# A change to a kernel

A Trainium2 kernel in raw Bass. Each change is traced through the code before it is run; then its result is given, and at the end why.

## The inputs

From the reference program:

~~~python
kernel_name = 'mk_decoder_postln_d2_seqx_r4_0cd960'
~~~

The reference program's inputs, by name, type and shape:

~~~text
x: float32 [8, 256, 512]
ctx_2048: float32 [8, 256, 512]
mask_Bx1x2048_fk1: float32 [8, 1, 512]
L0_attn_q_out: float32 [512, 512]
L0_attn_k_out: float32 [512, 512]
L0_attn_v_out: float32 [512, 512]
L0_attn_w_out: float32 [512, 512]
L0_xattn_Wq: float32 [256, 256]
L0_xattn_bq: float32 [256]
L0_xattn_Wk: float32 [256, 256]
L0_xattn_bk: float32 [256]
L0_xattn_Wv: float32 [256, 256]
L0_xattn_bv: float32 [256]
L0_ffn_W_router: float32 [512, 8]
L0_ffn_W_gate: float32 [512, 1376]
L0_ffn_W_up: float32 [512, 1376]
L0_ffn_W_down: float32 [1376, 512]
L0_ffn_sA_gate: float32 [512, 8]
L0_ffn_sB_gate: float32 [8, 1376]
L0_ffn_sA_up: float32 [512, 8]
L0_ffn_sB_up: float32 [8, 1376]
L0_ffn_sA_down: float32 [1376, 8]
L0_ffn_sB_down: float32 [8, 512]
L0_ffn_A_gate: float32 [8, 512, 8]
L0_ffn_B_gate: float32 [8, 8, 1376]
L0_ffn_A_up: float32 [8, 512, 8]
L0_ffn_B_up: float32 [8, 8, 1376]
L0_ffn_A_down: float32 [8, 1376, 8]
L0_ffn_B_down: float32 [8, 8, 512]
L0_ffn_expert_bias: float32 [8]
L1_attn_W_dq: float32 [512, 128]
L1_attn_W_uq: float32 [128, 512]
L1_attn_q_ln_g: float32 [128]
L1_attn_q_ln_b: float32 [128]
L1_attn_W_dkv: float32 [512, 128]
L1_attn_W_ukv: float32 [128, 1024]
L1_attn_kv_ln_g: float32 [128]
L1_attn_kv_ln_b: float32 [128]
L1_attn_W_o: float32 [512, 512]
L1_xattn_Wq: float32 [512, 2048]
L1_xattn_Wk: float32 [512, 512]
L1_xattn_Wv: float32 [512, 512]
L1_xattn_Wo: float32 [2048, 512]
L1_xattn_q_norm_w: float32 [128]
L1_xattn_k_norm_w: float32 [128]
L1_ffn_router_w: float32 [512, 8]
L1_ffn_gate_w: float32 [8, 512, 512]
L1_ffn_up_w: float32 [8, 512, 512]
L1_ffn_down_w: float32 [8, 512, 512]
L1_ffn_shared_gate_w: float32 [512, 512]
L1_ffn_shared_up_w: float32 [512, 512]
L1_ffn_shared_down_w: float32 [512, 512]
~~~

## The kernel

This version passes the check below. Parts that the changes do not touch are left out, as marked.

~~~python
from contextlib import ExitStack
import concourse.bass as bass
from concourse import mybir
F32 = mybir.dt.float32
BF16 = mybir.dt.bfloat16
F32R = mybir.dt.float32r
ALU = mybir.AluOpType
ACT = mybir.ActivationFunctionType
AX = mybir.AxisListType
P = 128
B = 8
T = 256
# ... lines 13 to 22 left out
        self.base, self.per, self.at, self.first = base, [0] * 8, {}, first
        for use, bank in turn:
            self.at[use] = (bank, self.per[bank])
            self.per[bank] += 1
        self.after = [n + turns * per for n, per in zip(base, self.per)]
# ... lines 28 to 37 left out
        self.after, self.now = self.last.after, self.loop
# ... lines 39 to 55 left out
def high_part_act(act, out, x):
    return act.copy(out.bitcast(F32R), x)
def subtract(engine, out, x, part):
    return engine.tensor_tensor(out.bitcast(F32R), x, part, ALU.subtract)
def split_matmul(pe, out, stationary, moving, start, stop, **more):
    pairs = [(0, 0), (0, 1), (1, 0)]
    for k, (a, b) in enumerate(pairs):
# ... lines 63 to 193 left out
def self_attention(core, name, x_src, x_dst, weights, latent):
# ... lines 195 to 216 left out
    with ExitStack() as ctx:
# ... lines 218 to 291 left out
        def _(pool):
            if latent:
# ... lines 294 to 297 left out
                for j, key in enumerate(("q_g", "kv_g")):
                    pool.dma_start(gamma[:, j:j + 1], weights[key].rearrange("(p a) -> p a", a=1)).then_inc(weights_loaded, 16)
                for j, key in enumerate(("q_b", "kv_b")):
# ... lines 301 to 316 left out
        def _(act):
            for key, w in {**whole_w, "o": w_o}.items():
                act.dma_start(w[:, :, :], weights[key].rearrange("(c p) n -> p c n", p=P)).then_inc(loaded[key], 16)
            def take_xT(turn, u, own):
                for j in range(2):
                    use = f"xT{j}.{u}"
                    wait_full(act, use, turn)
                    act.copy(xT[:, 2 * j:2 * j + 2, :], psum[uses.bank(use)][:, :].rearrange("p (c t) -> p c t", c=2))\
# ... lines 325 to 338 left out
            def sequence(turn, u, following):
# ... lines 340 to 345 left out
                for j in range(TT):
                    use = f"v{j}.{u}"
                    wait_full(act, use, turn)
                    act.copy(v[:, j, :], psum[uses.bank(use)][:, :]).then_inc(free[uses.bank(use)], 1)
# ... lines 350 to 361 left out
                def spread_out(c):
# ... lines 363 to 366 left out
                    act.copy(spread[:, c % 2, :], psum[uses.bank(use)][:, 0:T]).then_inc(free[uses.bank(use)], 1)
# ... lines 368 to 566 left out
                        ins = pe.matmul(bank[:, :], core.ident_bf[:, :], core.causal[:, :, :], start=False, stop=True)
                    else:
                        h = 4 * c + 2 * (k - 1)
                        pe.matmul(bank[:, :], qT[:, c, P:T], k_of_head[:, h:h + 2, :], start=True, stop=False)
                        ins = pe.matmul(bank[:, :].rearrange("p (h s) -> p h s", h=2)[:, :, P:T], core.ident_bf[:, :],
                                        core.causal[:, 0:2, :], start=False, stop=True)
                    done(ins, use)
                def transposes(n):
                    use, c, k = f"T{n}.{u}", n // 3, n % 3
                    wait_bank(pe, use, turn)
                    wait_free(pe, f"S{n}.{u}", turn)
                    for j in range(4):
                        ins = pe.transpose(psum[uses.bank(use)][:, j * P:(j + 1) * P],
                                           probs[:, n % 3, j * P:(j + 1) * P], core.ident[:, :])
                    done(ins, use)
                def context(c):
                    use = f"R{c}.{u}"
                    wait_bank(pe, use, turn)
                    pe.wait_ge(inverse_spread, b * 4 + (c + 1))
                    for t in range(TT):
                        ins = pe.transpose(psum[uses.bank(use)][:, t * P:(t + 1) * P],
                                           inverse_rows[:, c % 2, 4 * t:4 * t + 4, :].rearrange("p h d -> p (h d)"),
                                           core.ident[:, :])
                    done(ins, use)
                    use = f"O{c}.{u}"
                    wait_bank(pe, use, turn)
                    for k in (1, 2):
                        wait_free(pe, f"T{3 * c + k}.{u}", turn)
                    for i in range(4):
                        pe.matmul(psum[uses.bank(use)][DH * i:DH * i + DH, 0:T], v[:, 0, (4 * c + i) * DH:(4 * c + i + 1) * DH],
                                  probsT[:, c % 2, i, 0:T], start=True, stop=False)
                    for i in range(4):
                        ins = pe.matmul(psum[uses.bank(use)][DH * i:DH * i + DH, P:T], v[:, 1, (4 * c + i) * DH:(4 * c + i + 1) * DH],
                                        probsT[:, c % 2, i, T:3 * P], start=False, stop=True)
                    done(ins, use)
                for n in range(UNITS + LAG + 1):
                    if n < UNITS:
                        scores(n)
                    if LAG <= n < UNITS + LAG:
                        transposes(n - LAG)
                    m = n - LAG - 1
                    if m >= 0 and m % 3 == 2:
                        context(m // 3)
                    if n == FRONT_AT and following:
                        transpose_x(*following)
                if latent and following:
                    low_product(*following)
                for t in range(TT):
                    use = f"y{t}.{u}"
                    wait_bank(pe, use, turn)
                    if latent:
                        pe.wait_ge(loaded["o"], 16)
                        if t == 0:
                            wait_free(pe, f"O3.{u}", turn)
                    else:
                        wait_split("o")
                    for c in range(4):
                        if latent:
                            ins = pe.matmul(psum[uses.bank(use)][:, :], ctxT[:, c, t * P:(t + 1) * P], w_o[:, c, :],
                                            start=c == 0, stop=c == 3)
                            continue
                        if t == 0 and c >= 2:
                            pe.wait_ge(ctx_steps, b * 8 + (2 * c + 2))
                        ins = split_matmul(pe, psum[uses.bank(use)][:, :], [part[:, c, t * P:(t + 1) * P] for part in (ctx_high, ctx_rest)],
                                           (high_w["o"][:, c, :], rest_w["o"][:, c, :]), start=c == 0, stop=c == 3)
                    done(ins, use)
                if latent and following:
                    transpose_low(*following)
            uses.walk(pe, front, sequence)
SIZE = T
CH = SIZE // H
POS = D
PT = POS // P
PARTS = 3
PAIRS = [(0, 0), (0, 1), (1, 0), (0, 2), (1, 1), (2, 0)]
MASK_ROW = CH * len(PAIRS)
MAX_ROW = MASK_ROW + len(PAIRS)
ROWS = MAX_ROW + PARTS
SCALE = float(CH) ** -0.5
NEG = 1e6
# ... lines 647 to 656 stand in the diff
STACKED_MASK = 48
STACKED_MAX = 51
STACKED_ROWS = 53
def xattn_schedule(has_prev, own, has_next, has_second):
    steps = []
    def add(step):
        there = {"''": has_prev, "'": has_next, "+": has_second}
        for end in ("''", "'", "+"):
            if step[0].endswith(end):
                if there[end]:
                    steps.append(step)
                return
        if own:
            steps.append(step)
    for q in range(SLOTS + 4):
        if q < SLOTS:
            n = (q + UNIT_LEAD) // 2
            if q % 2 == 0:
                add(("exp", q))
# ... lines 676 to 690 stand in the diff
                add((kind + "'", (q - at) // 16 - 2))
        for step, at in ((("stats''", 0), 10), (("inverse''", 1), 18), (("stats''", 1), 49),
                         (("normalise''", 0), 57), (("inverse", 0), 50)):
            if q == at:
                add(step)
        for n in range(UNITS_IN_TAIL):
            if q == SLOTS + n:
                add(("score'", UNIT_LEAD // 2 + n))
        if q >= 5 and (q - 5) % 4 == 0:
            add(("context", (q - 5) // 4))
    return steps
def cross_attention_masked(core, name, x_src, ctx_src, x_dst, mask, mask_cols, weights):
    nc = core.nc
    def listed(tag, steps, ring):
        out = []
        for kind, n in steps:
            if kind in ("score", "score'"):
                out.append((f"{tag}{kind}{n}", (0, 2)[ring[0] % 2]))
                ring[0] += 1
            elif kind == "exp":
                out.append((f"{tag}exp{n}", (4, 5, 7)[n % 3]))
            elif kind in ("shift", "shift'", "project+", "values'"):
                out.append((f"{tag}{kind}{n}", (0, 2)[ring[0] % 2]))
                ring[0] += 1
            elif kind == "context" and n % 4 == 0:
                out.append((f"{tag}context{n // 4}", 6))
        return out
    first, lead, start, middle, without, last, end = (xattn_schedule(*there) for there in (
        (False, False, False, True), (False, False, True, True), (False, True, True, True), (True, True, True, True),
        (True, True, True, False), (True, True, False, False), (True, False, False, False)))
    ring = [0]
    before = BankUses(core.uses, listed("a", first, ring) + listed("b", lead, ring), 1)
    opening = BankUses(before.after, listed("0", start, ring) + listed("1", middle, ring), 1)
    looped = BankUses(opening.after, listed("0", middle, ring) + listed("1", middle, ring), TURNS - 2)
    ending = BankUses(looped.after, listed("0", without, ring) + listed("1", last, ring), 1)
    core.uses = ending.after
    full, free, psum = core.bank_full, core.bank_free, core.psum
    with ExitStack() as ctx:
        core.ctx_stage = ctx
        def sb(tag, shape, dtype=F32):
            return ctx.enter_context(nc.sbuf_tensor(f"{name}_{tag}", shape, dtype))
        def sem(tag):
            return core.semaphore(f"{name}_{tag}")
        def lasting_sem(tag):
            return core.ctx.enter_context(nc.semaphore(f"{name}_{tag}"))
        x = sb("x", [P, 2, TT, POS])
        z = sb("z", [P, 2, TT, POS])
        stats = sb("stats", [P, TT, 6])
        moments = sb("moments", [P, TT, 2])
        vareps = sb("vareps", [P, TT])
        rstd = sb("rstd", [P, TT])
        context = sb("context", [P, 2, TT, POS])
        target_mask = sb("target_mask", [P, 2, POS])
        out_mask = sb("out_mask", [P, 2, POS])
        source_mask = sb("source_mask", [P, B, PT])
        mask_rows = sb("mask_rows", [B, POS])
        mask_whole = sb("mask_whole", [B, 2, POS])
        mask_parts = sb("mask_parts", [B, 2, 2, POS])
        w_q = sb("w_q", [P, TT, SIZE])
        w_k = sb("w_k", [P, TT, SIZE])
        w_v = sb("w_v", [P, TT, SIZE])
        b_q = sb("b_q", [P, TT])
        b_k = sb("b_k", [P, TT])
        b_v = sb("b_v", [P, 2, SIZE])
        whole = sb("whole", [P, 2, TT, POS])
        parts = sb("parts", [P, 2, 2, TT, POS])
        stacked = [[sb(f"stacked_{w}{u}", [P, H // 2, POS]) for u in range(2)] for w in "qk"]
        v_biased = sb("v_biased", [P, 2, 2, SIZE])
        v = sb("v", [P, 2, PT, H, 2 * CH])
        minus_max = sb("minus_max", [P, 2, 4, PT])
        max_parts = sb("max_parts", [P, PT, 2, 2, 2])
        max_rows = sb("max_rows", [8, 2, POS])
        probs = sb("probs", [P, 8, POS])
        heads_out = sb("heads_out", [P, 2, POS])
        heads = sb("heads", [P, 2, POS])
        sums = sb("sums", [FOLD, 2, P])
        inverse = sb("inverse", [FOLD, 2, P])
        inverse_rows = sb("inverse_rows", [P, 2, POS])
        parts_dram = nc.dram_tensor(f"{name}_parts_dram", (2, 2, 2, SIZE, POS), F32).ap()
        mask_dram = nc.dram_tensor(f"{name}_mask_parts_dram", (2, B, len(STACKED_PAIRS), POS), F32).ap()
# ... lines 771 to 836 left out
        def _(sp):
# ... lines 838 to 852 left out
            def stack(b, u, part):
                for w in (1, 0):
                    for half in range(2):
                        for j, pair in enumerate(STACKED_PAIRS):
# ... lines 857 to 878 left out
            for w in range(2):
                for j, pair in enumerate(STACKED_PAIRS):
# ... lines 881 to 922 left out
                pool.memset(v[:, u, :, :, CH:2 * CH], 0.0).then_inc(cleared, 1)
                pool.wait_ge(cleared, 5 + 2 * u)
                pool.memset(v[:, u, :, :, CH:CH + 1], 1.0).then_inc(cleared, 1)
            def take_low(b, n):
                w, m = n // 2, n % 2
                pool.wait_ge(high_ready, b * 4 + (n + 1))
                subtract(pool, parts[:, w, 1, m, :], whole[:, w, m, :], parts[:, w, 0, m, :]).then_inc(low_ready, 1)
            def combine(b, u, n, loads):
                s = (b * 2 + n) * (COMBINE_STEPS // 2)
                pool.wait_ge(heads_read[n], b * 16 + 16)
                pool.wait_ge(inverse_loaded[n], b * 16 + 16)
                pool.tensor_tensor(heads[:, n, :], heads[:, n, :], inverse_rows[:, n, :], ALU.mult).then_inc(combine_steps, 1)
                pool.wait_ge(combine_steps, s + 1)
                pool.wait_ge(z_loaded[u], loads * 32)
                pool.tensor_tensor(heads[:, n, :], heads[:, n, :], out_mask[:, u, :], ALU.mult).then_inc(combine_steps, 1)
                pool.wait_ge(combine_steps, s + 2)
                pool.tensor_tensor(z[:, u, n, :], heads[:, n, :], z[:, u, n, :], ALU.add).then_inc(combine_steps, 1)
            def send_shift(b, u, n):
                pool.wait_ge(shift_copied, b * 4 + (n + 1))
                pool.sem_inc(pool_waited, 1)
                for half in range(2):
                    row = HALF * half + STACKED_MAX
                    pool.dma_start(stacked[0][u][row:row + 2, 2 * n:2 * n + 2, :],
                                   max_rows[4 * half:4 * half + 4, n % 2, :]).then_inc(shift_ready[n % 2], 16)
            def send_inverse(b, u, n):
                pool.wait_ge(inverted, b * 2 + (n + 1))
                pool.sem_inc(pool_waited, 1)
                pool.dma_start(inverse_dram[u, n].rearrange("h (k f) -> (h k) f", f=P), inverse[:, n, :]).then_inc(inverse_written[n], 16)
            def spread_inverse(b, u, n):
                pool.wait_ge(inverse_written[n], b * 16 + 16)
                pool.sem_inc(pool_waited, 1)
                pool.dma_start(inverse_rows[:, n, :], inverse_dram[u, n].unsqueeze(1).broadcast_to([H // 2, CH, POS]))\
                    .then_inc(inverse_loaded[n], 16)
            def run(steps, at, b, u):
                prev, own, second = ("stats''", 1) in steps, ("exp", 0) in steps, ("project+", 0) in steps
                following = ("values'", 0) in steps
                if own:
                    send_shift(b, u, 2)
                if prev:
                    send_inverse(b - 1, 1 - u, 1)
                    spread_inverse(b - 1, 1 - u, 1)
                    combine(b - 1, 1 - u, 1, at.loads(-1))
                if own:
                    send_shift(b, u, 3)
                if second:
                    for n in range(3):
                        take_low(b + 2, n)
                if following:
                    send_shift(b + 1, 1 - u, 0)
                if prev:
                    pool.wait_ge(moved, b * NORM_STEPS)
                    pool.tensor_tensor(rstd[:, :], vareps[:, :], core.minus_half[:, 0:TT], ALU.pow).then_inc(rstd_ready, 1)
                if own:
                    send_inverse(b, u, 0)
                if second:
                    take_low(b + 2, 3)
                if own:
                    spread_inverse(b, u, 0)
                if following:
                    send_shift(b + 1, 1 - u, 1)
                if own:
                    combine(b, u, 0, at.loads(0))
            every_sequence(pool, run)
        @block.scalar
        def _(act):
            act.dma_start(b_q[:, :], weights["bq"]).then_inc(constants_loaded, 16)
            act.dma_start(b_k[:, :], weights["bk"]).then_inc(constants_loaded, 16)
            act.dma_start(b_v[:, :, :], weights["bv"].rearrange("(a b n) -> a b n", a=1, b=1).broadcast_to([P, 2, SIZE]))\
                .then_inc(constants_loaded, 16)
            act.dma_start(source_mask[:, :, :], mask_cols).then_inc(constants_loaded, 16)
            act.wait_ge(constants_loaded, CONSTANTS)
            def run(steps, at, b, u):
                for kind, n in steps:
                    if kind == "exp":
                        if n >= 8:
                            c, s = divmod((n - 8) // 4, PT)
                            if s == PT - 1:
                                at.wait_full(act, f"context{c}")
                            else:
                                act.wait_ge(context_done, b * (4 * (PT - 1)) + (c * (PT - 1) + s + 1))
# ... lines 1003 to 1011 stand in the diff
                        act.sem_inc(shift_copied, 1)
                    if kind == "round+":
                        w, m = n // 2, n % 2
                        act.wait_ge(whole_ready, (b + 2) * 4 + (n + 1))
                        high_part_act(act, parts[:, w, 0, m, :], whole[:, w, m, :]).then_inc(high_ready, 1)
                    if kind == "mask'":
                        at.wait_free(act, f"values'{n}")
                        if isinstance(b, int) and b == -1:
                            act.wait_ge(cleared, 8)
                        for s in (2 * n, 2 * n + 1):
                            ins = act.activation(v[:, 1 - u, s, :, 0:CH], v_biased[:, n, s % 2, :].rearrange("p (h d) -> p h d", h=H),
                                                 ACT.Copy, scale=source_mask[:, b + 1, s:s + 1])
                        ins.then_inc(v_ready, 1)
                    if kind == "context" and n % 4 == 3:
                        c = n // 4
                        at.wait_full(act, f"context{c}")
                        if not (isinstance(b, int) and b == 0 and c < 2):
                            act.wait_ge(heads_written[c % 2], b * 32 + c // 2 * 16)
                        act.copy(heads_out[:, c % 2, :], psum[6]).then_inc(free[6], 1)
                        at.wait_free(act, f"context{c}")
                        act.sem_inc(heads_copied, 1)
            every_sequence(act, run)
        @block.vector
        def _(dve):
            dve.wait_ge(masks_loaded, 16)
            dve.tensor_scalar(mask_whole[:, 0, :], mask_rows[:, :], NEG / SCALE, None, ALU.mult).then_inc(mask_split, 1)
            dve.tensor_scalar(mask_whole[:, 1, :], mask_rows[:, :], 1.0, None, ALU.subtract).then_inc(mask_split, 1)
            dve.wait_ge(mask_split, 2)
            high_part(dve, mask_parts[:, :, 0, :], mask_whole[:, :, :]).then_inc(mask_split, 1)
            dve.wait_ge(mask_split, 3)
            subtract(dve, mask_parts[:, :, 1, :], mask_whole[:, :, :], mask_parts[:, :, 0, :]).then_inc(mask_split, 1)
            dve.wait_ge(constants_loaded, CONSTANTS)
            def run(steps, at, b, u):
                nb = b + 1
                for kind, n in steps:
                    if kind in ("score", "score'"):
                        use, h, t, c = f"{kind}{n}", n // 4 * 2, n % 4, n // 8
                        at.wait_full(dve, use)
                        dve.tensor_reduce(minus_max[:, c % 2, h % 4:h % 4 + 2, t], at.pair(use), AX.X, ALU.max, negate=True)\
                            .then_inc(free[at.bank(use)], 1)
                    if kind in ("maxima", "maxima'"):
                        owner = b if kind == "maxima" else nb
                        s = (owner * 4 + n) * 2
                        by_tile = minus_max[:, n % 2].rearrange("p (i g) t -> p t g i", g=2)
                        at.wait_free(dve, f"score{8 * n + 7}" if kind == "maxima" else f"score'{8 * n + 7}")
                        high_part(dve, max_parts[:, :, :, 0, :], by_tile).then_inc(max_steps, 1)
                        dve.wait_ge(max_steps, s + 1)
                        subtract(dve, max_parts[:, :, :, 1, :], by_tile, max_parts[:, :, :, 0, :]).then_inc(max_steps, 1)
                    if kind == "whole+":
                        w, m = n // 2, n % 2
                        at.wait_full(dve, f"project+{n}")
                        if n == 0 and not (isinstance(b, int) and b == -2):
                            dve.wait_ge(parts_written, (b + 2) * 32)
                        bank = at.bank(f"project+{n}")
                        dve.scalar_tensor_tensor(out=whole[:, w, m, :], in0=psum[bank], scalar=(b_q, b_k)[w][:, m:m + 1],
                                                 in1=target_mask[:, u, :], op0=ALU.add, op1=ALU.mult).then_inc(free[bank], 1)
                        at.wait_free(dve, f"project+{n}")
                        dve.sem_inc(whole_ready, 1)
                    if kind == "bias'":
                        at.wait_full(dve, f"values'{n}")
                        bank = at.bank(f"values'{n}")
                        dve.tensor_tensor(v_biased[:, n], psum[bank].rearrange("p (s n) -> p s n", s=2), b_v[:, :, :], ALU.add).then_inc(free[bank], 1)
                    if kind in ("inverse", "inverse''"):
                        owner = b if kind == "inverse" else b - 1
                        dve.wait_ge(sums_loaded[n], owner * 16 + 16)
                        dve.reciprocal(inverse[:, n, :], sums[:, n, :]).then_inc(inverted, 1)
                    if kind in ("stats", "stats''"):
                        owner, of = (b, u) if kind == "stats" else (b - 1, 1 - u)
                        dve.wait_ge(combine_steps, (owner * 2 + (n + 1)) * (COMBINE_STEPS // 2))
                        dve.bn_stats(stats[:, n, :], z[:, of, n, :]).then_inc(moved, 1)
                        if n == 1:
                            m = owner * NORM_STEPS
                            dve.wait_ge(moved, m + 2)
                            dve.memset(vareps[:, :], EPS).then_inc(moved, 1)
                            for t in range(TT):
                                ins = dve.bn_aggr(moments[:, t, :], stats[:, t, :])
                            ins.then_inc(moved, 1)
                            dve.wait_ge(moved, m + 4)
                            dve.tensor_scalar(vareps[:, :], moments[:, :, 1], EPS, None, ALU.add).then_inc(moved, 1)
                    if kind == "normalise''":
# ... lines 1092 to 1097 left out
        def _(pe):
            pe.wait_ge(constants_loaded, CONSTANTS)
            def run(steps, at, b, u):
                for kind, n in steps:
                    if kind in ("score", "score'"):
                        use, h, t = f"{kind}{n}", n // 4, n % 4
                        ahead = 1 if kind == "score'" else 0
                        to = u ^ ahead
                        at.wait_bank(pe, use)
                        if n in (0, 16):
                            for w in range(2):
                                pe.wait_ge(stacked_ready[w][to][n // 16], at.loads(ahead) * 8 * 16)
                        for half in range(2):
                            rows = slice(HALF * half, HALF * half + STACKED_MAX)
                            ins = pe.matmul(at.pair(use)[:, half, :], stacked[0][to][rows, h, t * P:(t + 1) * P].bitcast(F32R),
                                            stacked[1][to][rows, h, :].bitcast(F32R), start=True, stop=True)
                        ins.then_inc(full[at.bank(use)], 1)
                    if kind in ("shift", "shift'"):
                        owner = b if kind == "shift" else b + 1
# ... lines 1117 to 1191 left out
def feed_forward_lora(core, name, x_src, x_dst, weights):
# ... lines 1193 to 1205 left out
    with ExitStack() as ctx:
# ... lines 1207 to 1297 left out
        def _(act):
# ... lines 1299 to 1307 left out
            with act.Fori(0, TURNS) as turn:
                for u in range(2):
                    for j in range(2):
                        use = f"xT{j}.{u}"
                        wait_full(act, use, turn)
                        act.copy(xT[:, 2 * j:2 * j + 2, :], psum[uses.bank(use)][:, :].rearrange("p (c t) -> p c t", c=2))\
# ... lines 1314 to 1320 left out
                    act.copy(lowT[:, :, :], psum[uses.bank(use)][0:NLP, :].rearrange("p (g t) -> p g t", g=2))\
# ... lines 1322 to 1330 left out
                    act.copy(hAT[:, :], psum[uses.bank(use)][0:NLP, 0:T]).then_inc(free[uses.bank(use)], 1)
# ... lines 1332 to 1406 left out
        def _(pe):
            pe.wait_ge(first_loaded, 32)
            with pe.Fori(0, TURNS) as turn:
                for u in range(2):
# ... lines 1411 to 1431 left out
                    def dense(j):
# ... lines 1433 to 1440 left out
                        for g, (high, rest) in enumerate(((w_gate, gate_rest), (w_up, up_rest))):
# ... lines 1442 to 1445 left out
                    def low_rank(j):
# ... lines 1447 to 1449 left out
                        for g, w in enumerate((b_gate, b_up)):
# ... lines 1451 to 1549 left out
def cross_attention_grouped(core, name, x_src, ctxT_src, x_dst, half_way, weights):
# ... lines 1551 to 1564 left out
    def every_unit(engine, period):
        period(Period(before_first, 0, None, None, -1, -1, None, 1, 0), False, False, True)
        last, last_turn = before_first, 0
        for half, (opening, looped, closing) in enumerate(parts):
# ... lines 1569 to 1580 left out
    with ExitStack() as ctx:
# ... lines 1582 to 1774 left out
        def _(act):
# ... lines 1776 to 1782 left out
            def period(x_now, prev, own, following):
# ... lines 1784 to 1792 left out
                def q_out(what, of, nth):
                    square(what, of, nth)
                    act.copy(q_rows[:, int(what[-1]), :], psum[bank_of(x_now, what, of)][:, :]).then_inc(free[bank_of(x_now, what, of)], 1)
# ... lines 1796 to 1807 left out
                for n, step in enumerate(grouped_schedule(prev, own, following)):
                    left = own
                    for what, whose, h in step:
# ... lines 1811 to 1830 left out
                        elif what == "k":
                            square(what, of, of_w * 5)
                            act.copy(k_rows[:, :, :].rearrange("p t n -> p (t n)"), psum[bank_of(x_now, what, of)][:, :])\
# ... lines 1834 to 1863 left out
        def _(dve):
# ... lines 1865 to 1879 left out
            def period(x_now, prev, own, following):
# ... lines 1881 to 1892 left out
                def maxima(s):
# ... lines 1894 to 1939 left out
                for n, step in enumerate(grouped_schedule(prev, own, following)):
# ... lines 1941 to 1947 left out
                    for what, whose, h in step:
                        of = u if whose == "own" else 1 - u
                        of_w = {"prev": w - 1, "own": w, "next": w + 1}[whose]
                        if what == "S":
                            maxima(h)
# ... lines 1953 to 2008 left out
        def _(pe):
            def period(x_now, prev, own, following):
# ... lines 2011 to 2022 left out
                for n, step in enumerate(grouped_schedule(prev, own, following)):
# ... lines 2024 to 2129 left out
def mixture(core, name, x_src, x_dst, slot_x, slot_y, weights):
# ... lines 2131 to 2133 left out
    with ExitStack() as ctx:
# ... lines 2135 to 2149 left out
        before = sb("before", [P, P], BF16)
# ... lines 2151 to 2216 left out
        def _(sp):
# ... lines 2218 to 2221 left out
            for m, key in enumerate(("sg", "su", "sd")):
# ... lines 2223 to 2226 left out
            for e in range(E):
# ... lines 2228 to 2234 left out
                for m, key in enumerate(("g", "u", "d")):
# ... lines 2236 to 2286 left out
        def _(act):
            act.dma_start(router[:, :, :], weights["r"].rearrange("(c p) n -> p c n", p=P)).then_inc(router_loaded, 16)
            act.dma_start(table[:, :], weights["table"]).then_inc(router_loaded, 16)
            with act.Fori(0, NT // AT_ONCE) as some:
                for u in range(AT_ONCE):
                    act.wait_ge(first_full, some * AT_ONCE + (u + 2))
                    act.wait_ge(logits_full, some * AT_ONCE + 1)
                    act.copy(xT[:, u], psum[XT + u].rearrange("p (c t) -> p c t", c=KC)).then_inc(first_ready, 1)
            act.wait_ge(routed, 1)
            act.activation(score[:, :], top[:, :], ACT.Sigmoid).then_inc(score_ready, 1)
            def take_xT(t, u, first=False):
# ... lines 2298 to 2300 left out
                act.copy(xT[:, u], psum[XT + u].rearrange("p (c t) -> p c t", c=KC)).then_inc(xT_ready, 1)
            def step(t, u, first=False, last=False):
# ... lines 2303 to 2311 left out
                act.copy(hT[:, u], psum[XT + u].rearrange("p (c t) -> p c t", c=KC)).then_inc(hT_ready, 1)
# ... lines 2313 to 2591 left out
~~~

## The check

Each version is built for the chip and then run in the instruction-level simulator with its race detector on. The run must end, and the outputs must be finite and agree with the reference within bounds. A version can fail by a data race, a semaphore race, a deadlock, NaN or inf, wrong values, a read of memory that it has not written, or a refusal by the build. The simulator fills memory that was never written with NaN and refuses most reads of bytes that still belong to an earlier tile.

## Change 1, to the kernel above

~~~diff
--- before.py
+++ after.py
@@ -647,10 +647,13 @@
 UNIT_LEAD = 36
 UNITS_IN_TAIL = 1
 MAXIMA_AT = 12
-SHIFT_AT = 15
+SHIFT_AT = 18
+COPY_AT = 18
 SLOTS = 4 * 16
 PIECES_AT = (34, 38, 42, 51)
 VALUES_AT = (6, 19)
+LEAD_PIECES_AT = (0, 2, 4, 6)
+LEAD_VALUES_AT = (10, 14)
 FOLD = 32
 HALF = 64
 STACKED_PAIRS = ((0, 0), (0, 1), (1, 0))
@@ -676,15 +679,15 @@
                 add(("exp", q + 1))
             if q % 2 == 0 and q >= 2 * UNITS_IN_TAIL:
                 add(("score", n) if n < 32 else ("score'", n - 32))
-        for n, start in enumerate(PIECES_AT):
+        for n, start in enumerate(PIECES_AT if own or not has_next else LEAD_PIECES_AT):
             for kind, at in (("project+", 0), ("finish+", 0), ("whole+", 2), ("round+", 3)):
                 if q == start + at:
                     add((kind, n))
-        for n, start in enumerate(VALUES_AT):
+        for n, start in enumerate(VALUES_AT if own else LEAD_VALUES_AT):
             for kind, at in (("values'", 0), ("more'", 0), ("bias'", 2), ("mask'", 3)):
                 if q == start + at:
                     add((kind, n))
-        for kind, at in (("maxima", MAXIMA_AT), ("shift", SHIFT_AT)):
+        for kind, at in (("maxima", MAXIMA_AT), ("shift", SHIFT_AT), ("copy", COPY_AT)):
             if q in (at, at + 16):
                 add((kind, (q - at) // 16 + 2))
             if q in (at + 32, at + 48):
@@ -1003,9 +1006,8 @@
                         at.wait_full(act, f"exp{n}")
                         act.activation(probs[:, n % 8, :], psum[at.bank(f"exp{n}")], ACT.Exp, scale=SCALE)\
                             .then_inc(free[at.bank(f"exp{n}")], 1)
-                    if kind in ("shift", "shift'"):
-                        to = u if kind == "shift" else 1 - u
-                        use = f"{kind}{n}"
+                    if kind in ("copy", "copy'"):
+                        use = f"shift{n}" if kind == "copy" else f"shift'{n}"
                         at.wait_full(act, use)
                         act.copy(max_rows[:, n % 2, :], psum[at.bank(use)][0:8, :]).then_inc(free[at.bank(use)], 1)
                         at.wait_free(act, use)
~~~

### Trace

1. The diff, hunk by hunk.
   - Constants: `SHIFT_AT` goes from 15 to 18. `COPY_AT = 18`, `LEAD_PIECES_AT = (0, 2, 4, 6)` and `LEAD_VALUES_AT = (10, 14)` are new.
   - `xattn_schedule`: the starts for `project+`, `finish+`, `whole+`, `round+`, and for `values'`, `more'`, `bias'`, `mask'`, now depend on `own` and `has_next`. A step kind `copy` (and `copy'`) is added. This moves the order of uses of the PSUM ring, banks 0 and 2.
   - ACT: the copy of the shift's `psum` rows into `max_rows` (`free[...]`, `shift_copied`) is keyed on `copy` and `copy'` instead of `shift` and `shift'`.

2. New names. `copy` steps come from the tuple `(("maxima", MAXIMA_AT), ("shift", SHIFT_AT), ("copy", COPY_AT))`. Both have the same `at`, so every `shift` has a `copy` with the same `n` right behind it. `use` is rebuilt as `shift{n}` or `shift'{n}`, which are the names that `listed` registers. `copy` is not in `listed`, so it takes no ring slot. The `add` filter treats `copy'` by the `'` suffix, like `shift'`. The names match.

3. Range. `shift` now falls at q = 18 and 34, and `shift'` at q = 50 and 66. The loop is `range(SLOTS + 4)`, that is q up to 67, so q = 66 is still emitted. `maxima` runs at 12, 28, 44 and 60, always before its shift. The pool sends shift n into pairs `2 * n:2 * n + 2` of `stacked[0]`; `exp` step n is emitted near q = n, so shift 2 (exps from 32) and shift 3 (exps from 48) are produced at 18 and 34, ahead of need. This ordering closes.

4. Does the dropped `to` variable matter on ACT? The printed body uses `max_rows[:, n % 2, :]`, `psum[at.bank(use)]` and `free`, none of which needs `to`. Closed for the printed lines.

5. The lead run is `(False, False, True, True)`: `own` is false and `has_next` is true, so it takes the lead positions.
   - Step order: project+0 at q=0; whole+0 then project+1 at q=2; round+0 at q=3; whole+1 then project+2 at q=4; whole+2 then project+3 at q=6; whole+3 at q=8; round+3 at q=9. Then values'0 at 10, bias'0 at 12, mask'0 at 13, values'1 at 14, bias'1 at 16.
   - Scores: `n = (q + 36) // 2` reaches 32 only at q=28, and `own` is false, so no score lies between these.
   - Ring: at most two uses are live. project+2 reuses project+0's bank after whole+0 at q=2. No cycle.
   - whole+0 with b = -1 waits for `parts_written` at 32. The SP lines that raise it are left out.

6. The first run `(False, False, False, True)` has `not has_next`, so it keeps `PIECES_AT`, and with `own` false it has no scores. Nothing changes there.

7. Runs with `own` and `second` keep `PIECES_AT = (34, 38, 42, 51)`, but shift 3 has moved to q = 34, the same q as project+0. Does the two-bank ring still turn? `listed` gives `(0, 2)[ring[0] % 2]` in step order, for `score`, `score'`, `shift`, `shift'`, `project+` and `values'`.
   - q=34, in the order of the `add` calls: n = 35, so score'3 takes bank X; then project+0 takes bank Y; then shift3 takes bank X, followed by copy3.
   - q=36: score'4 (n = 36) takes bank Y, and after it in the list comes whole+0 (34 + 2), because the score `add` stands before the pieces loop.

8. Engine by engine at q=34 to 36 in such a run.
   - DVE, in list order: reduce score'3, freeing X. Then score'4: `at.wait_full(dve, use)`. Only after that does whole+0 run its `scalar_tensor_tensor` with `.then_inc(free[bank], 1)` on Y.
   - PE, in list order: score'3 on X, project+0 and finish+0 on Y, shift3 on X after score'3 is freed, then score'4 with `at.wait_bank(pe, use)` on Y. Y's previous use is project+0, freed only by whole+0.
   - So PE waits at score'4 for whole+0, and DVE waits at score'4 for PE's `full` increment before it can reach whole+0. The cycle is closed on two in-order streams.

9. Is there a way out? Another engine could break it only by freeing Y for project+0. The printed free for `project+` is whole+0 alone; round+ on ACT reads `whole`, not PSUM. The body of `wait_bank` is left out, but `at` is a count of uses per bank, and score'4 is the next use of Y after project+0. `core.bank_full` for score'4 comes only from `ins.then_inc(full[at.bank(use)], 1)` behind that wait.

10. Why the old positions turned: shift3 was at q=31. Then q=34 gave score'3 on X and project+0 on Y, and q=36 gave score'4 on X. DVE reduced it and went on to whole+0, which freed Y before q=38. The shift at 34 put one more ring use between project+0 and score'4 and flipped the parity.

11. Remaining places.
    - q=18: score27 on X, shift2 on Y, values'1 at 19 on X, score28 at 20 on Y, bias'1 at 21 frees X, score29 at 22 on X. Turns.
    - q=50: score'11 on X, shift'0 on Y, project+3 at 51 on X, score'12 at 52 on Y, whole+3 at 53 frees X, score'13 at 54 on X. Turns.
    - q=66: shift'1 after score'18 at 64. Nothing follows in the run's ring. Turns.
    - Only q=34 jams.

12. Forecast: the `start` run, the first with `own`, `has_next` and `has_second` all true, should lock at score'4. PE needs bank Y from whole+0, and DVE cannot reach whole+0 until score'4 is full. This holds on every schedule, since both streams are in order. The steps before it show no earlier fault in the printed lines.

Verdict before the run: it deadlocks (chance of passing: 4 in 100).

### Result

The version deadlocked.

~~~text
DeadlockException: Deadlock detected!
simulate(): machine quiescent with 14 timeline(s) still parked — deadlock:
  Core 0: ACT waits for DVE, DVE waits for PE, PE waits for ACT.
  The program has branches, so an instruction said to be still to come may never run.
  Core 0: ACT is stuck at I-4068 (TensorCopy, kernel.py:57): x0_whole_ready (Sem149) is 8 and must be >= 9. DVE I-5819 (EventSemaphore, just before kernel.py:1052) would add 1, but comes 3 instructions after I-5814, where DVE is stuck; 15 more instructions would add to it.
  Core 0: DVE is stuck at I-5814 (TensorReduce, kernel.py:1052): bank_full2 (Sem102) is 58 and must be >= 59. PE I-6937 (Matmult, kernel.py:1114) would add 1, but comes 1 in
~~~

## Trying a fix

Step 8 found it. `x0_whole_ready` at 8 is ACT's `round+0` with b = 0; `bank_full2` 58 of 59 is DVE's `score'4`, so Y is bank 2. `project+0` must follow `shift3`; position 35 does that and keeps the new shift positions.

~~~diff
--- before.py
+++ after.py
@@ -651,5 +651,5 @@
 COPY_AT = 18
 SLOTS = 4 * 16
-PIECES_AT = (34, 38, 42, 51)
+PIECES_AT = (35, 38, 42, 51)
 VALUES_AT = (6, 19)
 LEAD_PIECES_AT = (0, 2, 4, 6)
~~~

The ring becomes score'3 on X, shift3 on Y, project+0 on X, score'4 on Y. Y is freed by copy3, and whole+0 at 37 frees X before score'5 at 38. The later pieces at 38, 42 and 51 also turn. The risk lies in left-out SP and PE lines, above all with the early lead pieces, and in a race that the deadlock hid. Chance of passing: 85 in 100.

The patched version passed the check.

The pass bears out that the ring turns with `project+` 0 at 35. The patched version was not run on a chip. The patch cures the fault: shift and copy stay at 18, and only piece 0's steps start one slot later, in the first run too. "must follow `shift3`" is too strong. By the same count, with a start at 33 the next use of `project+` 0's bank would be shift 3, which ACT's `copy` consumes. `whole+` 0 at 35 would then stand ahead of `score'` 4 on DVE, and no DVE step ahead of it would wait for shift 3, so the ring would turn there too (not run). No other printed place needs mending.

## Why change 1 failed

Where DVE raises a `free` count that PE waits for, it must do so ahead of any DVE step that waits for PE's next use of that bank, or for PE work queued behind it. With shift 3 at 34, `score'` 4 took the bank of `project+` 0, and DVE waited for `score'` 4 ahead of `whole+` 0. Before the change shift 3 stood at 31, so `score'` 3 and 4 shared one bank and `project+` 0 had the other until `whole+` 0 freed it.

The rule is the code's semaphore waits on in-order streams; the Trainium skill names unsatisfiable semaphore waits as a cause of kernel hangs, so a chip would hang too (not run).

The trace in hindsight. The forecast of a deadlock was right. Steps 7 and 8 decided it, and they hold; step 12 named the `start` run, which the message bears out.

Steps 8 and 9 rested on the left-out bodies of `wait_bank` and PE's `project+` branch. The deadlock, and the pass of the patched version, in which the order of ring uses changed and the waits did not, settle that doubt for the jam. Step 8 shows a PE and DVE cycle, while the message says that PE waits for ACT. Likely PE waits on bank 2's free count, to which ACT's later copies also add; ACT itself is stuck behind the same `whole+` 0.

To carry over. When a step that takes a slot in a shared alternating bank ring is moved, relist the slots in step order, and check that each bank's freeing step stands, on its own in-order engine, before every step that waits, directly or through another engine, for that bank's next use or for work queued behind it.
